# A change to a kernel

A Trainium2 kernel in raw Bass. Each change is traced through the code before it is run; then its result is given, and at the end why.

## The kernel

This version passes the check below. Parts that the changes do not touch are left out, as marked.

~~~python
import concourse.bass as bass
from concourse import mybir
from concourse.alu_op_type import AluOpType as ALU
from contextlib import ExitStack
F32 = mybir.dt.float32
BF16 = mybir.dt.bfloat16
F16 = mybir.dt.float16
I32 = mybir.dt.int32
U32 = mybir.dt.uint32
I8 = mybir.dt.int8
ACT = mybir.ActivationFunctionType
AX = mybir.AxisListType
P = 128
B, S, D = 4, 256, 256
TT = S // P
DC = D // P
H0, KV0, HD0 = 32, 8, 8
H1, KV1, HD1 = 16, 4, 16
VD = KV0 * HD0
HEADS, WIDTH = (H0, H1), (HD0, HD1)
PARTS = 3
PAIRS = [(a, c) for a in range(PARTS) for c in range(PARTS)]
MAX_AT = P - PARTS
CLEARED_FROM = 64
LANE, SLOPE, FIRST = 32, 1, 2
WIN, LEAD = 32, HD0 + 1
QUAD = P // WIN
QUADS = (H0 // QUAD, H1 // QUAD)
UNITS = (H0, QUADS[1] * 3)
IN_HALF = ((H0 // 2, H0 // 2), (QUADS[1], 2 * QUADS[1]))
AT_ONCE = 2
OUT_BLOCKS = 4
PRODUCTS = tuple(n // AT_ONCE for n in UNITS)
FIRST_HALF = tuple(n // AT_ONCE for n, _ in IN_HALF)
CROSS, PRIV = 1024, 128
CB = CROSS // P
FH, TOP, NK, KD = 8, 8, 45, 64
NH = FH // 2
ROW = PRIV + D
FIRST_HEADS = 3
GROUPS = TT * FH
HALF = TOP // 2
ON_DVE = (3, 3, 3, 5)
ON_PE_MOST = TOP - min(ON_DVE)
RING, PROBS, BANKS = 8, 4, 5
FACTORS = 4
HEAD_SETS = [(0, 0, FH), (1, 0, FH), (0, 0, 1), (0, 1, FIRST_HEADS), (0, FIRST_HEADS, FH)]
TOPS = [(b, n) for b in range(B) for n in ((2, 3, 4, 1) if b == 0 else (0, 1))]
LN_EPS = 1e-5
Q_EPS = 1e-7
ROUND = 1.5 * 2.0 ** 23
RSQRT_SEED = float(0x5F3759DF)
NEWTON = 3
MASKED = -3.0e38
PE_PLAN = """
    fold:0.0 norm0:0.0 up:0.0 up:0.1 up:0.2 up:0.3 fold:0.1 norm0:0.1 down:0.0 sim:0.0 up:0.4 up:0.5 up:0.6 up:0.7 qkv0:0.0
    down:0.1 keep:0.0 sim:0.1 add:0.0 add:0.1 max0:0.0 max0:0.1 max0:0.2 max0:0.3 max0:0.4 max0:0.5 add:0.2 max0:0.6 max0:0.7
    max0:0.8 add:0.3 max0:0.9 max0:0.10 max0:0.11 max0:0.12 max0:0.13 max0:0.14 max0:0.15 max0:0.16 add:0.4 max0:0.17 max0:0.18
    max0:0.19 max0:0.20 max0:0.21 norm0:1.1 add:0.5 up:1.4 up:1.5 up:1.6 up:1.7 add:0.6 max0:0.22 max0:0.23 max0:0.24 max0:0.25
    max0:0.26 max0:0.27 add:0.7 down:1.1 max0:0.28 max0:0.29 max0:0.30 max0:0.31 keep:1.0 add:0.8 sim:1.0 nm0:0.0 sim:1.1
    sc0:0.0 sc0:0.1 sc0:0.2 sc0:0.3 sc0:0.4 add:0.9 pv0:0.0 pv0:0.1 sc0:0.5 sc0:0.6 sc0:0.7 sc0:0.8 sc0:0.9 pv0:0.2 sc0:0.10
    sc0:0.11 pv0:0.3 sc0:0.12 sc0:0.13 pv0:0.4 sc0:0.14 sc0:0.15 add:0.10 pv0:0.5 pv0:0.6 sc0:0.16 sc0:0.17 sc0:0.18 sc0:0.19
    pv0:0.7 sc0:0.20 pv0:0.8 sc0:0.21 sc0:0.22 add:0.11 pv0:0.9 pv0:0.10 sc0:0.23 sc0:0.24 sc0:0.25 sc0:0.26 sc0:0.27 pv0:0.11
    sc0:0.28 pv0:0.12 sc0:0.29 sc0:0.30 sc0:0.31 pv0:0.13 add:0.12 pv0:0.14 pv0:0.15 add:0.13 ctx0:0.0 qkv0:1.0 flip0:0.0
    norm0:2.1 add:0.14 proj0:0.0 up:2.4 up:2.5 up:2.6 up:2.7 add:0.15 down:2.1 max0:1.0 add:0.16 max0:1.1 max0:1.2 max0:1.3
    max0:1.4 max0:1.5 add:0.17 max0:1.6 max0:1.7 max0:1.8 max0:1.9 max0:1.10 add:0.18 max0:1.11 max0:1.12 max0:1.13 max0:1.14
    max0:1.15 max0:1.16 max0:1.17 max0:1.18 add:0.19 max0:1.19 max0:1.20 max0:1.21 max0:1.22 max0:1.23 max0:1.24 max0:1.25
    max0:1.26 add:0.20 sim:2.0 max0:1.27 max0:1.28 max0:1.29 max0:1.30 max0:1.31 keep:2.0 norm1:0.0 qkv1:0.0 add:0.21 qkv1:0.1
    qkv1:0.2 sim:2.1 max1:0.0 nm0:1.0 max1:0.1 add:0.22 sc0:1.0 sc0:1.1 sc0:1.2 sc0:1.3 sc0:1.4 add:0.23 pv0:1.0 pv0:1.1 sc0:1.5
    sc0:1.6 sc0:1.7 sc0:1.8 sc0:1.9 pv0:1.2 sc0:1.10 sc0:1.11 pv0:1.3 sc0:1.12 add:0.24 pv0:1.4 pv0:1.5 sc0:1.13 sc0:1.14
    sc0:1.15 sc0:1.16 sc0:1.17 pv0:1.6 sc0:1.18 sc0:1.19 pv0:1.7 sc0:1.20 sc0:1.21 add:0.25 pv0:1.8 pv0:1.9 sc0:1.22 sc0:1.23
    sc0:1.24 sc0:1.25 pv0:1.10 sc0:1.26 sc0:1.27 pv0:1.11 sc0:1.28 sc0:1.29 pv0:1.12 sc0:1.30 sc0:1.31 pv0:1.13 nm1:0.0 add:0.26
    pv0:1.14 pv0:1.15 max1:0.2 ctx0:1.0 turnq:0.0 add:0.27 flip0:1.0 qkv0:2.0 proj0:1.0 norm0:3.1 add:0.28 up:3.4 up:3.5 up:3.6
    up:3.7 add:0.29 max1:0.3 max1:0.4 down:3.1 max0:2.0 max0:2.1 max0:2.2 max0:2.3 add:0.30 max0:2.4 max0:2.5 max0:2.6 max0:2.7
    max0:2.8 add:0.31 max0:2.9 max0:2.10 max0:2.11 max0:2.12 max0:2.13 max0:2.14 max0:2.15 max0:2.16 max0:2.17 max0:2.18
    max0:2.19 max0:2.20 max0:2.21 max0:2.22 max0:2.23 max0:2.24 max0:2.25 add:0.32 add:0.33 max0:2.26 max0:2.27 max0:2.28
    max0:2.29 max0:2.30 add:0.34 max0:2.31 sim:3.0 max1:0.5 quant:0.0 keep:3.0 nm0:2.0 add:0.35 sc1:0.0 sc1:0.1 nm1:0.1 pv1:0.0
    sim:3.1 pv1:0.1 sc1:0.2 add:0.36 ctx1:0.0 pv1:0.2 sc1:0.3 sc1:0.4 sc1:0.5 sc0:2.0 pv1:0.3 add:0.37 sc0:2.1 sc0:2.2 sc0:2.3
    sc0:2.4 pv1:0.4 pv1:0.5 sc0:2.5 pv0:2.0 sc0:2.6 add:0.38 pv0:2.1 pv0:2.2 sc0:2.7 sc0:2.8 sc0:2.9 sc0:2.10 sc0:2.11 pv0:2.3
# ... lines 80 to 100 stand in the diff
    up:0.7 init:0.1 qkv0:0.0 down:0.1 texp:0.3 keep:0.0 init:0.2 sim:0.1 texp:0.4 tanh:0.0 diag:0.0 tanh:0.1 diag:0.1 texp:0.1
    tanh:0.2 diag:0.2 tanh:0.3 diag:0.3 tanh:0.4 diag:0.4 tanh:0.5 diag:0.5 norm0:1.1 tanh:0.6 diag:0.6 up:1.4 up:1.5 up:1.6
    tanh:0.7 up:1.7 diag:0.7 tanh:0.8 gate:0.0 down:1.1 diag:0.8 keep:1.0 sim:1.0 nm0:0.0 tanh:0.9 sim:1.1 diag:0.9 sc0:0.0
    sc0:0.1 sc0:0.2 sc0:0.3 texp:1.0 sc0:0.4 sc0:0.5 tanh:0.10 sc0:0.6 sc0:0.7 sc0:0.8 sc0:0.9 sc0:0.10 diag:0.10 sc0:0.11
    sc0:0.12 sc0:0.13 tanh:0.11 sc0:0.14 sc0:0.15 sc0:0.16 sc0:0.17 diag:0.11 sc0:0.18 sc0:0.19 sc0:0.20 sc0:0.21 ev0:0.0
    texp:1.1 sc0:0.22 tanh:0.12 sc0:0.23 sc0:0.24 sc0:0.25 sc0:0.26 sc0:0.27 diag:0.12 sc0:0.28 tanh:0.13 sc0:0.29 sc0:0.30
    sc0:0.31 diag:0.13 ev0:0.1 tanh:0.14 diag:0.14 flip0:0.0 qkv0:1.0 norm0:2.1 tanh:0.15 proj0:0.0 up:2.4 diag:0.15 up:2.5
    up:2.6 tanh:0.16 up:2.7 diag:0.16 gate:0.1 down:2.1 tanh:0.17 diag:0.17 tanh:0.18 diag:0.18 tanh:0.19 diag:0.19 tanh:0.20
    diag:0.20 sim:2.0 tanh:0.21 keep:2.0 norm1:0.0 diag:0.21 qkv1:0.0 qkv1:0.1 tanh:0.22 qkv1:0.2 sim:2.1 diag:0.22 texp:2.0
    nm0:1.0 tanh:0.23 diag:0.23 sc0:1.0 sc0:1.1 sc0:1.2 sc0:1.3 sc0:1.4 sc0:1.5 tanh:0.24 sc0:1.6 sc0:1.7 gate:1.0 diag:0.24
    sc0:1.8 sc0:1.9 sc0:1.10 sc0:1.11 sc0:1.12 sc0:1.13 tanh:0.25 sc0:1.14 sc0:1.15 sc0:1.16 diag:0.25 sc0:1.17 sc0:1.18
    sc0:1.19 ev0:1.0 texp:2.1 sc0:1.20 sc0:1.21 tanh:0.26 sc0:1.22 sc0:1.23 sc0:1.24 sc0:1.25 sc0:1.26 sc0:1.27 diag:0.26
    sc0:1.28 sc0:1.29 sc0:1.30 sc0:1.31 ev0:1.1 tanh:0.27 diag:0.27 turnq:0.0 tanh:0.28 flip0:1.0 diag:0.28 qkv0:2.0 proj0:1.0
    norm0:3.1 tanh:0.29 diag:0.29 up:3.4 up:3.5 up:3.6 tanh:0.30 up:3.7 diag:0.30 down:3.1 tanh:0.31 diag:0.31 tanh:0.32
    diag:0.32 tanh:0.33 diag:0.33 gate:1.1 tanh:0.34 diag:0.34 sim:3.0 tanh:0.35 quant:0.0 keep:3.0 diag:0.35 nm0:2.0 sc1:0.0
    tanh:0.36 sc1:0.1 sc1:0.2 sc1:0.3 texp:3.0 diag:0.36 sim:3.1 ev1:0.0 sc1:0.4 sc1:0.5 tanh:0.37 sc1:0.6 sc1:0.7 diag:0.37
    sc1:0.8 sc1:0.9 sc1:0.10 sc1:0.11 tanh:0.38 sc0:2.0 sc0:2.1 diag:0.38 sc0:2.2 sc0:2.3 sc0:2.4 sc0:2.5 ev1:0.1 out1:0.0
    texp:3.1 tanh:0.39 sc0:2.6 sc0:2.7 sc0:2.8 sc0:2.9 diag:0.39 sc0:2.10 sc0:2.11 sc0:2.12 sc0:2.13 sc0:2.14 sc0:2.15 tanh:0.40
    sc0:2.16 sc0:2.17 gate:2.0 diag:0.40 sc0:2.18 sc0:2.19 sc0:2.20 tanh:0.41 sc0:2.21 diag:0.41 sc0:2.22 sc0:2.23 sc0:2.24
    sc0:2.25 sc0:2.26 tanh:0.42 sc0:2.27 sc0:2.28 sc0:2.29 diag:0.42 sc0:2.30 ev0:2.0 sc0:2.31 norm1:1.0 ev0:2.1 tanh:0.43
    qkv1:1.0 diag:0.43 qkv0:3.0 qkv1:1.1 qkv1:1.2 flip1:0.0 tanh:0.44 diag:0.44 tanh:0.45 flip0:2.0 diag:0.45 proj0:2.0
    tanh:0.46 diag:0.46 tanh:0.47 diag:0.47 tanh:0.48 diag:0.48 tanh:0.49 diag:0.49 turnq:1.0 tanh:0.50 gate:2.1 diag:0.50
    nm0:3.0 tanh:0.51 diag:0.51 quant:1.0 sc0:3.0 sc0:3.1 sc0:3.2 sc0:3.3 out1:1.0 sc0:3.4 sc0:3.5 sc0:3.6 sc0:3.7 sc0:3.8
    sc0:3.9 sc0:3.10 sc0:3.11 tanh:0.52 sc0:3.12 sc0:3.13 diag:0.52 sc0:3.14 sc0:3.15 sc0:3.16 sc0:3.17 tanh:0.53 sc0:3.18
    ev0:3.0 diag:0.53 sc0:3.19 sc0:3.20 sc0:3.21 sc0:3.22 sc0:3.23 sc0:3.24 sc0:3.25 tanh:0.54 sc0:3.26 sc0:3.27 sc0:3.28
    sc0:3.29 diag:0.54 sc0:3.30 sc0:3.31 ev0:3.1 sc1:1.0 sc1:1.1 tanh:0.55 sc1:1.2 sc1:1.3 norm1:2.0 diag:0.55 ev1:1.0 gate:3.0
    sc1:1.4 sc1:1.5 sc1:1.6 sc1:1.7 tanh:0.56 diag:0.56 sc1:1.8 sc1:1.9 sc1:1.10 sc1:1.11 ev1:1.1 tanh:0.57 qkv1:2.0 diag:0.57
    qkv1:2.1 qkv1:2.2 flip0:3.0 tanh:0.58 proj0:3.0 diag:0.58 flip1:1.0 tanh:0.59 diag:0.59 tanh:0.60 diag:0.60 sc1:2.0 sc1:2.1
    sc1:2.2 sc1:2.3 turnq:2.0 tanh:0.61 ev1:2.0 quant:2.0 diag:0.61 sc1:2.4 sc1:2.5 out1:2.0 sc1:2.6 tanh:0.62 sc1:2.7 sc1:2.8
    sc1:2.9 diag:0.62 sc1:2.10 sc1:2.11 norm1:3.0 ev1:2.1 tanh:0.63 qkv1:3.0 diag:0.63 qkv1:3.1 gate:3.1 flip1:2.0 norm1:3.1
    qkv1:3.2 qkv1:3.3 turnq:3.0 sc1:3.0 sc1:3.1 turnq:3.1 quant:3.0 sc1:3.2 quant:3.1 sc1:3.3 out1:3.0 sc1:3.4 sc1:3.5 out1:3.1
    ev1:3.0 sc1:3.6 sc1:3.7 sc1:3.8 sc1:3.9 flip1:3.0 sc1:3.10 sc1:3.11 ev1:3.1 flip1:3.1
"""
# ... lines 134 to 140 stand in the diff
    max0:0.24 max0:0.25 max0:0.26 max0:0.27 dots:0.8 mix:0.0 zs:0.8 max0:0.28 acc:0.8 max0:0.29 max0:0.30 max0:0.31 nm0:0.0
    dots:0.9 topv:1.0 zs:0.9 topi:1.0 acc:0.9 topp:1.0 dots:0.10 topl:1.0 zs:0.10 topv:1.1 acc:0.10 dots:0.11 topw:1.0 topi:1.1
    zs:0.11 topp:1.1 acc:0.11 dots:0.12 topl:1.1 zs:0.12 dots:0.13 acc:0.12 topw:1.1 zs:0.13 norm0:2.1 acc:0.13 dots:0.14
    over0:0.0 over0:0.1 zs:0.14 acc:0.14 dots:0.15 split0:1.0 zs:0.15 res0:0.0 acc:0.15 hs:2.4 dots:0.16 hs:2.5 hs:2.6 zs:0.16
    mix:0.1 acc:0.16 hs:2.7 res0:0.1 norm1:0.0 dots:0.17 max0:1.0 zs:0.17 acc:0.17 max0:1.1 max0:1.2 dots:0.18 max0:1.3 max0:1.4
    zs:0.18 max0:1.5 acc:0.18 max0:1.6 max0:1.7 max0:1.8 max0:1.9 max0:1.10 dots:0.19 max0:1.11 max0:1.12 zs:0.19 max0:1.13
    acc:0.19 max0:1.14 max0:1.15 max0:1.16 max0:1.17 max0:1.18 dots:0.20 max0:1.19 max0:1.20 zs:0.20 max0:1.21 acc:0.20
    max0:1.22 max0:1.23 max0:1.24 max0:1.25 max0:1.26 dots:0.21 max0:1.27 max0:1.28 topv:2.0 zs:0.21 max0:1.29 acc:0.21
# ... lines 149 to 169 stand in the diff
    acc:0.59 fin1:1.0 dots:0.60 res0:3.0 max1:2.8 zs:0.60 max1:2.9 acc:0.60 max1:2.10 max1:2.11 round1:2.0 dots:0.61 nm1:2.0
    zs:0.61 acc:0.61 lift1:2.1 over1:2.0 out1:2.0 dots:0.62 norm1:3.0 zs:0.62 acc:0.62 dots:0.63 zs:0.63 acc:0.63 over1:2.1
    mix:3.1 max1:3.0 res0:3.1 max1:3.1 max1:3.2 max1:3.3 norm1:3.1 fin1:2.0 lift1:3.0 round1:3.0 round1:3.1 max1:3.4 max1:3.5
    max1:3.6 max1:3.7 nm1:3.0 max1:3.8 max1:3.9 max1:3.10 lift1:3.1 max1:3.11 out1:3.0 nm1:3.1 out1:3.1 lift1:3.2 over1:3.0
    fin1:3.0 over1:3.1 fin1:3.1
"""
SP_PLAN = """
    x:0.0 weights:0.0 weights:0.1 weights:0.2 weights:0.3 ones:0.0 res:0.0 x:1.0 store0:0.0 stack0:0.0 x:2.0 x:3.0 store0:1.0
    stack0:1.0 res:1.0 store0:2.0 stack0:2.0 res:2.0 store0:3.0 stack0:3.0 out:0.0 res:3.0 out:1.0 out:2.0 out:3.0 out:3.1
"""
PER_BATCH = {"norm0": 1, "up": CB // 2, "down": 1, "fold": 4, "sim": 2 * TT, "keep": 1, "qkv0": 2, "max0": H0, "nm0": 1,
             "ctx0": TT, "flip0": 1, "proj0": 1, "norm1": 1, "qkv1": 3, "turnq": 1, "quant": 1, "max1": UNITS[1], "nm1": TT,
             "sc0": UNITS[0], "sc1": UNITS[1], "ctx1": TT, "flip1": 1, "proj1": 1}
PER_CALL = dict({k: 1 for k in PER_BATCH}, fold=2, sim=2, qkv0=2, ctx0=TT, max1=2, sc1=2)
def pair_of(n):
    return n // 4, n % 4 // 2, n % 2
def quad_of(n):
    if n < QUADS[1]:
        return n, 0, 0
    k = n - QUADS[1]
    return 2 * (k // 4) + k % 2, 1, k % 4 // 2
def block_of(a):
    return slice(HD0 * PARTS * a, HD0 * PARTS * (a + 1))
def lanes_of(b, n):
    if n == 0:
        return 0, slice(0, P), QUADS[1]
    if b < B - 1:
        return 1, slice(0, P), UNITS[1]
    return 1, slice(P // 2 * (n - 1), P // 2 * n), QUADS[1] * (n + 1)
def first_tiles(b, n):
    return slice(n, n + 1) if b == 0 else slice(0, TT)
def first_columns(b, n):
    at = first_tiles(b, n)
    return slice(P * at.start, P * at.stop)
def tiles_of(b, n):
    return slice(0, TT) if b < B - 1 else slice(n, n + 1)
def columns_of(b, n):
    at = tiles_of(b, n)
    return slice(P * at.start, P * at.stop)
def projections(b, n):
    return 3 * (b + 1) if b < B - 1 else 3 * b + 2 * (n + 1)
def lane(u):
    return slice(LANE * u, LANE * (u + 1))
def read(plan):
    calls = []
    for word in plan.split():
        stage, at = word.split(":")
        b, n = at.split(".")
        calls.append((stage, int(b), int(n)))
    return calls
def before(calls, users):
    last, found = None, {}
    for call in calls:
        if call[0] in users:
            found[call], last = last, call
    return found
class Turns:
    def __init__(self, calls):
        self.bank, self.earlier, order = {}, {}, []
        for stage, b, n in calls:
            for k in range(PER_CALL.get(stage, 0)):
                use = stage, PER_BATCH[stage] * b + PER_CALL[stage] * n + k
                self.bank[use] = len(order) % BANKS
                self.earlier[use] = order[-BANKS] if len(order) >= BANKS else None
                order.append(use)
class Chain:
    def __init__(self, eng, sem):
        self.eng, self.sem, self.n = eng, sem, 0
    def mark(self, ins):
        self.n += 1
        ins.then_inc(self.sem, 1)
    def settle(self, but=0):
        self.eng.wait_ge(self.sem, self.n - but)
    def link(self, ins):
        self.mark(ins)
        self.settle()
def half_at(g, half):
    n = 2 * g + half
    return n % RING, n // RING, divmod(n - RING, 2) if n >= RING else None
def top_count(b, t):
# ... lines 250 to 253 left out
def build(nc, x, consts, w, tab, out):
    ctx = ExitStack()
    with ctx:
# ... lines 257 to 266 left out
        scored = [(int(s[2]), UNITS[int(s[2])] * b + PER_CALL[s] * m + k) for s, b, m in PE if s in ("sc0", "sc1")
# ... lines 268 to 315 left out
        topi = sb("topi", [P, 2, FH, TOP], U32)
# ... lines 317 to 336 left out
        zs = sb("zs", [P, FACTORS, TOP])
        diag = sb("diag", [P, 2, ON_PE_MOST, P])
        acc = sb("acc", [P, 2, TT, D])
# ... lines 340 to 363 left out
        hs = sb("hs", [P, CB, S])
# ... lines 365 to 387 left out
        drained = {k: sem(f"drained_{k}") for k in PER_BATCH if k not in ("ctx0", "ctx1", "sc0", "sc1")}
        drained["ctx0"], drained["ctx1"] = heads_ready
        drained["sc0"], drained["sc1"] = exp_done = [sem("exp0_done"), sem("exp1_done")]
# ... lines 391 to 396 left out
        scores_ready = [filled["sc0"], filled["sc1"]]
# ... lines 398 to 507 left out
        def _(pe):
            mm = nc.tensor.matmul
            tr = nc.tensor.transpose
            handed = before(PE, ("pv0", "pv1"))
# ... lines 512 to 521 left out
            def norm0(b, n):
# ... lines 523 to 525 left out
                flip_tiles(bank("norm0", b + n), xn, full(ident), first_tiles(b, n)).then_inc(filled["norm0"], 1)
            def up(b, j):
                n, m = divmod(j, CB // 2)
                at = first_columns(b, n)
                if m == 0:
                    pe.wait_ge(drained["norm0"], b + n + 1)
# ... lines 532 to 535 left out
                ps = bank("up", CB // 2 * b + j)[:, :].rearrange("p (a t) -> p a t", t=S)
# ... lines 537 to 540 left out
                ins.then_inc(filled["up"], 1)
            def down(b, n):
                at = first_columns(b, n)
                ps = bank("down", b + n)
                for cb in range(CB):
                    if cb % 2 == 0:
                        pe.wait_ge(hs_ready, CB // 2 * (b + n) + cb // 2 + 1)
                    ins = mm(ps[:, at], wdown[:, cb, :], hs[:, cb, at], start=(cb == 0), stop=(cb == CB - 1))
                ins.then_inc(filled["down"], 1)
# ... lines 550 to 557 left out
            def sim(b, t):
                if b == 0 and t == 0:
                    pe.wait_ge(drained["fold"], 4)
                if b == 0 or t == 0:
                    pe.wait_ge(drained["down"], b + 1 + (t if b == 0 else 1))
# ... lines 563 to 565 left out
            def keep(b, _):
                pe.wait_ge(drained["down"], b + 2)
# ... lines 568 to 581 left out
            def qkv0(b, _):
                if b == 0:
                    pe.wait_ge(att_in, ATT_IN)
                pe.wait_ge(drained["norm0"], b + 2)
                ps = bank("qkv0", 2 * b)
# ... lines 587 to 590 left out
                ins.then_inc(filled["qkv0"], 1)
                ps = bank("qkv0", 2 * b + 1)
                for c in range(DC):
                    mm(ps[:, 0:S], wk0[:, c, :], xnT[:, c, :], start=(c == 0), stop=(c == DC - 1))
                values_of(ps, wv0, xnT, bv0).then_inc(filled["qkv0"], 1)
            def norm1(b, n):
                pe.wait_ge(xn1_ready, b + n + 1)
                flip_tiles(bank("norm1", b + n), xn1, full(ident), tiles_of(b, n)).then_inc(filled["norm1"], 1)
            def qkv1(b, n):
# ... lines 600 to 604 left out
                pe.wait_ge(drained["norm1"], b + call + 1)
                ps = bank("qkv1", 3 * b + n)
# ... lines 607 to 617 left out
                ins.then_inc(filled["qkv1"], 1)
            def turnq(b, n):
# ... lines 620 to 622 left out
                flip_tiles(bank("turnq", b + n)[:, 0:S].bitcast(BF16), qb, full(identb), tiles_of(b, n)).then_inc(filled["turnq"], 1)
            def quant(b, n):
                if b == 0:
                    pe.wait_ge(halves, 3)
                pe.wait_ge(drained["turnq"], b + n + 1)
                ps = bank("quant", b + n)
# ... lines 629 to 632 left out
                ins.then_inc(filled["quant"], 1)
# ... lines 634 to 641 left out
            def max1(b, n):
                units = [quad_of(AT_ONCE * n + i) for i in range(AT_ONCE)]
                _, tq, tk = units[0]
                if n in (0, FIRST_HALF[1]):
                    if b == 0:
                        pe.wait_ge(halves, 2)
                    pe.wait_ge(drained["qkv1"], projections(b, tq))
                q, k = slice(tq * P, (tq + 1) * P), slice(tk * P, (tk + 1) * P)
                near = tq == tk
                to = [bank("max1", UNITS[1] * b + AT_ONCE * n + i) for i in range(AT_ONCE)]
# ... lines 652 to 654 left out
                for j in range(QUAD):
                    last = j == QUAD - 1
                    for ps, (u, _, _) in zip(to, units):
                        ins = mm(ps[:, j * P:(j + 1) * P], q1[lane(u), j, q], k1[lane(u), k], start=not near, stop=not near or last)
                        if last:
                            ins.then_inc(filled["max1"], 1)
            def nm0(b, _):
# ... lines 662 to 664 left out
                ps = bank("nm0", b)[:, 0:P].bitcast(BF16)
                for t in range(TT):
                    ins = tr(ps[0:PARTS * H0, t * P:(t + 1) * P], nparts[:, t, :, :].rearrange("p a h -> p (a h)"), full(identb))
                ins.then_inc(filled["nm0"], 1)
            def nm1(b, n):
                t, lanes, _ = lanes_of(b, n)
                if t == 0:
                    pe.wait_ge(drained["max1"], UNITS[1] * b + QUADS[1])
                else:
                    pe.wait_ge(nmax1_ready, b + n)
                ps = bank("nm1", TT * b + n)
                for j in range(QUAD):
                    ins = tr(ps[0:lanes.stop, j * P:(j + 1) * P], nwide[:, t, j, 0:lanes.stop], full(ident))
                ins.then_inc(filled["nm1"], 1)
# ... lines 679 to 687 left out
            def sc1(b, n):
                units = [quad_of(AT_ONCE * n + i) for i in range(AT_ONCE)]
                _, tq, tk = units[0]
                if n in (0, FIRST_HALF[1]):
                    pe.wait_ge(drained["nm1"], TT * b + tq + 1)
                elif b == B - 1 and n == FIRST_HALF[1] + QUADS[1] // AT_ONCE:
                    pe.wait_ge(drained["nm1"], TT * b + 3)
                q, k = slice(tq * P, (tq + 1) * P), slice(tk * P, (tk + 1) * P)
                near = tq == tk
                to = [bank("sc1", UNITS[1] * b + AT_ONCE * n + i)[:, :].rearrange("p (j q) -> p j q", q=P) for i in range(AT_ONCE)]
# ... lines 698 to 701 left out
            def outs_for(layer, b, n):
                half = int(n >= FIRST_HALF[layer])
                earlier = handed[("pv0", "pv1")[layer], b, 0]
# ... lines 705 to 708 left out
            def pv0(b, n):
                if n == 0:
                    pe.wait_ge(drained["qkv0"], 2 * (b + 1))
# ... lines 712 to 720 left out
            def pv1(b, n):
                if n in (0, FIRST_HALF[1]):
                    pe.wait_ge(drained["qkv1"], projections(b, n // FIRST_HALF[1]))
# ... lines 724 to 729 left out
            def ctx0(b, _):
                pe.wait_ge(ctx_in[0], 2 * (b + 1))
                for t in range(TT):
                    ps = bank("ctx0", TT * b + t)
                    for blk in range(OUT_BLOCKS):
                        ins = tr(ps[:, blk * P:(blk + 1) * P], ctxT[:, blk, t * P:(t + 1) * P], full(ident))
                    ins.then_inc(filled["ctx0"], 1)
            def ctx1(b, t):
                pe.wait_ge(ctx_in[1], 2 * b + t + 1)
                ps = bank("ctx1", TT * b + t)
# ... lines 740 to 742 left out
                ins.then_inc(filled["ctx1"], 1)
            def flip0(b, _):
                pe.wait_ge(heads_ready[0], TT * (b + 1))
                flip_tiles(bank("flip0", b), heads, full(ident)).then_inc(filled["flip0"], 1)
            def flip1(b, n):
                at = tiles_of(b, n)
                pe.wait_ge(heads_ready[1], TT * b + at.stop)
                flip_tiles(bank("flip1", b + n), heads, full(ident), at).then_inc(filled["flip1"], 1)
# ... lines 751 to 759 left out
            def proj0(b, _):
                if b == 0:
                    pe.wait_ge(late_in, LATE_IN)
                pe.wait_ge(drained["flip0"], b + 1)
                project(bank("proj0", b), wo0, bo0, slice(0, TT)).then_inc(filled["proj0"], 1)
            def proj1(b, n):
                pe.wait_ge(drained["flip1"], b + n + 1)
                project(bank("proj1", b + n), wo1, bo1, tiles_of(b, n)).then_inc(filled["proj1"], 1)
            def add(_, g):
# ... lines 769 to 772 left out
                for k in range(ON_DVE[b], TOP):
                    ins = mm(experts[:, s // FH, :], diag[:, g % 2, k - ON_DVE[b], :], rows[:, half_at(g, k // HALF)[0], k % HALF, PRIV:ROW],
                             start=(s % FH == 0 and k == ON_DVE[b]), stop=(s % FH == FH - 1 and k == TOP - 1))
                ins.then_inc(up_done, 1)
            stages = {"norm0": norm0, "up": up, "down": down, "fold": fold, "sim": sim, "keep": keep, "qkv0": qkv0,
                      "max0": max0, "nm0": nm0, "sc0": sc0, "pv0": pv0, "ctx0": ctx0, "flip0": flip0, "proj0": proj0,
                      "norm1": norm1, "qkv1": qkv1, "turnq": turnq, "quant": quant, "max1": max1, "nm1": nm1, "sc1": sc1,
                      "pv1": pv1, "ctx1": ctx1, "flip1": flip1, "proj1": proj1, "add": add}
# ... lines 781 to 783 left out
        def _(act):
            fn = nc.scalar.activation
            handed = before(ACTE, ("norm1", "flip0", "flip1"))
# ... lines 787 to 803 left out
            def norm0(b, n):
                at = first_columns(b, n)
                if b >= 1:
                    act.wait_ge(filled["up"], CB // 2 * (b + 1))
                    act.wait_ge(filled["qkv0"], 2 * b)
                ps = bank("norm0", b + n)[:, :].rearrange("p (c t) -> p c t", t=S)
                fn(xnT[:, :, at], ps[:, :, at], ACT.Copy).then_inc(drained["norm0"], 1)
            def up(b, j):
# ... lines 812 to 815 left out
                ps = bank("up", CB // 2 * b + j)[:, :].rearrange("p (a t) -> p a t", t=S)
                wait_from(act, hs_ready, CB // 2 * b + j - 1)
                if b >= 1 and m == 0:
                    act.wait_ge(filled["down"], b + 1)
                for a in range(2):
                    cb = 2 * m + a
                    fn(tanh_at(b, j)[:, a, :], ps[:, a, at], ACT.Tanh, bias=bup_half[:, cb:cb + 1], scale=0.5)
                    ins = fn(hs[:, cb, at], ps[:, a, at], ACT.Identity, bias=bup[:, cb:cb + 1])
                ins.then_inc(drained["up"], 1)
            def down(b, n):
# ... lines 826 to 828 left out
                ps = bank("down", b + n)
                wait_from(act, filled["sim"], 2 * TT * b)
                wait_from(act, filled["keep"], b)
                fn(h2T[:, at], ps[:, at], ACT.Identity, bias=bdown[:, 0:1], scale=0.5).then_inc(drained["down"], 1)
# ... lines 833 to 847 left out
            def qkv0(b, _):
# ... lines 849 to 851 left out
                ps = bank("qkv0", 2 * b)
# ... lines 853 to 859 left out
                ins.then_inc(drained["qkv0"], 1)
                ps = bank("qkv0", 2 * b + 1)
# ... lines 862 to 864 left out
                fn(v0at, ps[:, S:S + TT * VD].rearrange("p (t g d) -> p t g d", t=TT, d=HD0), ACT.Copy)\
                    .then_inc(drained["qkv0"], 1)
            def qkv1(b, n):
                ps = bank("qkv1", 3 * b + n)
# ... lines 869 to 884 left out
                ins.then_inc(drained["qkv1"], 1)
            def free_headsT(call):
                if call:
                    stage, b, n = call
                    reader, n = {"norm1": ("qkv1", projections(b, n)), "flip0": ("proj0", b + 1), "flip1": ("proj1", b + n + 1)}[stage]
# ... lines 890 to 894 left out
            def norm1(b, n):
                free_headsT(handed["norm1", b, n])
                copy_turned("norm1", b, n, x1T)
            def flip0(b, _):
                free_headsT(handed["flip0", b, 0])
                copy_out("flip0", b, headsT[:, :, :])
            def flip1(b, n):
                free_headsT(handed["flip1", b, n])
                copy_turned("flip1", b, n, headsT)
            def proj0(b, _):
                wait_from(act, x1_ready, TT * (b - 1))
                copy_out("proj0", b, proj[:, b % 2, :, :])
            def turnq(b, n):
                at = columns_of(b, n)
                ps = bank("turnq", b + n)[:, 0:S].bitcast(BF16).rearrange("p (c t) -> p c t", t=S)
                fn(qbT[:, :, at], ps[:, :, at], ACT.Copy).then_inc(drained["turnq"], 1)
            def quant(b, n):
                at = tiles_of(b, n)
                ps = bank("quant", b + n)[:, :].rearrange("p (t d) -> p t d", d=D)
                fn(qf[:, at, :], ps[:, at, :], ACT.Copy).then_inc(drained["quant"], 1)
            def out1(b, n):
# ... lines 916 to 919 left out
            def exponent(layer, n):
                at = nth[layer, n]
                ps = bank(("sc0", "sc1")[layer], n)
# ... lines 923 to 928 left out
            def sc1(b, m):
# ... lines 930 to 940 left out
            def nm0(b, _):
                wait_from(act, scores_ready[0], H0 * b)
                ps = bank("nm0", b)[:, 0:P].bitcast(BF16)
                wait_from(act, nmax_in, 16 * b)
                fn(full(nmaxT), ps[0:PARTS * H0, :], ACT.Copy).then_inc(drained["nm0"], 1)
                act.wait_ge(drained["nm0"], b + 1)
# ... lines 947 to 951 left out
            def tanh(_, g):
# ... lines 953 to 955 left out
            def diagonals(_, g):
# ... lines 957 to 959 left out
                for k in range(own, TOP):
                    ins = fn(diag[:, g % 2, k - own, :], ident[:, :], ACT.Copy, scale=zs[:, g % FACTORS, k:k + 1])
                ins.then_inc(diag_ready, 1)
            stages = {"init": init, "norm0": norm0, "up": up, "down": down, "fold": fold, "sim": sim, "keep": keep, "texp": texp,
                      "qkv0": qkv0, "qkv1": qkv1, "norm1": norm1, "flip0": flip0, "flip1": flip1, "proj0": proj0,
                      "turnq": turnq, "quant": quant, "out1": out1, "sc0": sc0, "sc1": sc1, "ev0": ev0, "ev1": ev1,
                      "nm0": nm0, "gate": gate, "tanh": tanh, "diag": diagonals}
# ... lines 967 to 969 left out
        def _(dve):
            v = nc.vector
            c = Chain(dve, chain)
            handed = before(DVE, ("over0", "over1"))
# ... lines 974 to 993 left out
            def norm0(b, n):
# ... lines 995 to 1001 left out
            def hidden(b, j):
                n, m = divmod(j, CB // 2)
                dve.wait_ge(drained["up"], CB // 2 * b + j + 1)
                to = hs[:, 2 * m:2 * m + 2, first_columns(b, n)]
# ... lines 1006 to 1017 left out
            def top_index(b, n):
                t, first, end = HEAD_SETS[n]
                for half in range(2):
                    for h in range(first, end):
                        ins = v.max_index(topi[:, half, h, :], top[:, half, h, :], half_scores(t, half, h))
# ... lines 1023 to 1040 left out
            def top_lookup(b, n):
# ... lines 1042 to 1048 left out
                views = [(slice(0, 2 * FH), full(bestij).rearrange("p a h k -> p (a h) k"), full(topi).rearrange("p a h k -> p (a h) k"),
                          full(picked).rearrange("p a n -> p (a n)"))] if whole else \
                    [(slice(FH * a + first, FH * a + end), bestij[:, a, hd, :], topi[:, a, hd, :], picked[:, a, TOP * first:TOP * end])
# ... lines 1052 to 1073 left out
            def split0(b, _):
                hot_free()
                dve.wait_ge(drained["qkv0"], 2 * (b + 1))
# ... lines 1077 to 1085 left out
            def dots(_, g):
# ... lines 1087 to 1108 left out
            def add_up(_, g):
# ... lines 1110 to 1115 left out
                for k in range(own):
                    row, factor, total = rows[:, half_at(g, k // HALF)[0], k % HALF, PRIV:ROW], zs[:, r, k:k + 1], acc[:, k % 2, t, :]
# ... lines 1118 to 1131 left out
            def max1(b, m):
                u, tq, tk = quad_of(m)
                wait_from(dve, filled["nm1"], TT * (b - 1) + tq + 1 if b else 0)
                dve.wait_ge(filled["max1"], UNITS[1] * b + m + 1)
                ps = turn[turns.bank["max1", UNITS[1] * b + m]]
                to = nmaxd[:, :, u] if tk else nlanes[:, tq, :, u, 0]
                v.tensor_reduce(to, ps[:, :].rearrange("p (j k) -> p j k", k=P), AX.X, ALU.max, negate=True)\
                    .then_inc(drained["max1"], 1)
            def nm0(b, _):
                less = nrest
                dve.wait_ge(drained["max0"], H0 * (b + 1))
                wait_from(dve, filled["nm0"], b)
# ... lines 1144 to 1147 left out
            def nm1(b, n):
                _, lanes, units = lanes_of(b, n + 1)
                u = slice(lanes.start // LANE, lanes.stop // LANE)
                dve.wait_ge(drained["max1"], UNITS[1] * b + units)
                v.tensor_tensor(nlanes[:, 1, :, u, 0], nlanes[:, 1, :, u, 0], nmaxd[:, :, u], ALU.min).then_inc(nmax1_ready, 1)
            def lift1(b, n):
                t, lanes, units = lanes_of(b, n)
                dve.wait_ge(filled["nm1"], TT * b + n + 1)
                dve.wait_ge(filled["max1"], UNITS[1] * b + units)
                ps = turn[turns.bank["nm1", TT * b + n]]
                to = q1[lanes, :, t * P:(t + 1) * P]
                v.tensor_tensor(to, to, ps[lanes, :].rearrange("p (j q) -> p j q", q=P), ALU.add).then_inc(drained["nm1"], 1)
            def over(layer, b, t):
                stage, heads_of, d = ("ctx0", "ctx1")[layer], HEADS[layer], WIDTH[layer]
                earlier = handed[("over0", "over1")[layer], b, t]
# ... lines 1163 to 1174 left out
            def over0(b, t):
                over(0, b, t)
            def over1(b, t):
                over(1, b, t)
            def mix(b, t):
                dve.wait_ge(acc_done, GROUPS * b + FH * (t + 1))
                c.link(v.tensor_tensor(acc[:, 0, t, :], acc[:, 0, t, :], acc[:, 1, t, :], ALU.add))
                dve.wait_ge(up_done, GROUPS * b + FH * (t + 1))
                v.tensor_tensor(mixed[:, :], acc[:, 0, t, :], experts[:, t, :], ALU.add).then_inc(mixed_ready, 1)
            def res0(b, t):
# ... lines 1185 to 1187 left out
                if t == 0:
                    dve.wait_ge(drained["proj0"], b + 1)
# ... lines 1190 to 1192 left out
            def norm1(b, n):
# ... lines 1194 to 1196 left out
            def round1(b, n):
# ... lines 1198 to 1202 left out
                dve.wait_ge(filled["norm1"], b + n + 1)
# ... lines 1204 to 1208 left out
            def out1(b, n):
# ... lines 1210 to 1212 left out
                dve.wait_ge(drained["quant"], b + n + 1)
# ... lines 1214 to 1218 left out
            def fin1(b, n):
# ... lines 1220 to 1223 left out
                dve.wait_ge(filled["proj1"], b + n + 1)
                ps = turn[turns.bank["proj1", b + n]][:, :].rearrange("p (t d) -> p t d", d=D)
                v.scalar_tensor_tensor(gate1[:, at, :], gate1[:, at, :], 0.5, ps[:, at, :], ALU.mult, ALU.mult)\
                    .then_inc(drained["proj1"], 1)
                dve.wait_ge(drained["proj1"], b + n + 1)
                v.tensor_tensor(gate1[:, at, :], x1[:, b % 2, at, :], gate1[:, at, :], ALU.add).then_inc(y_ready, 1)
            stages = {"norm0": norm0, "hs": hidden, "topv": top_values, "topi": top_index, "topp": top_pairs, "topl": top_lookup,
                      "topw": top_weights, "split0": split0, "dots": dots, "zs": factors, "acc": add_up,
                      "max0": max0, "max1": max1, "nm0": nm0, "nm1": nm1, "lift1": lift1, "over0": over0, "over1": over1, "mix": mix,
                      "res0": res0, "norm1": norm1, "round1": round1, "out1": out1, "fin1": fin1}
# ... lines 1234 to 1302 left out
~~~

## The check

Each version is built for the chip and then run in the instruction-level simulator with its race detector on. The run must end, and the outputs must be finite and agree with the reference within bounds. A version can fail by a data race, a semaphore race, a deadlock, NaN or inf, wrong values, a read of memory that it has not written, or a refusal by the build. The simulator fills memory that was never written with NaN and refuses most reads of bytes that still belong to an earlier tile. The race detector takes semaphore waits and drains, with what follows from them, as order. Queue order serves between TensorE's matmuls and transposes, except in the row-tile case below; on another engine it does not order a compute instruction's write after an earlier compute instruction's read, whatever the distance. It also counts as data races, when nothing orders them, two engines on one PSUM bank and 32-partition quadrant, reads included; two matmuls from different row tiles of one tiling mode into one bank and quadrant; and two Pool instructions in which different Q7 cores both read or both write the same 16 partitions, the cores being counted from each operand's start partition. A wait on an engine's compute instruction covers its earlier compute instructions. Most reads of SBUF or PSUM bytes last written under another tensor's name are refused, padding included.

## Change 1, to the kernel above

~~~diff
--- before.py
+++ after.py
@@ -80,21 +80,22 @@
     sc0:2.12 pv0:2.4 sc0:2.13 sc0:2.14 add:0.39 pv0:2.5 pv0:2.6 sc0:2.15 sc0:2.16 sc0:2.17 sc0:2.18 sc0:2.19 pv0:2.7 sc0:2.20
     sc0:2.21 pv0:2.8 sc0:2.22 add:0.40 pv0:2.9 pv0:2.10 sc0:2.23 sc0:2.24 sc0:2.25 add:0.41 pv0:2.11 pv0:2.12 sc0:2.26 sc0:2.27
     sc0:2.28 sc0:2.29 sc0:2.30 sc0:2.31 pv0:2.13 ctx1:0.1 pv0:2.14 norm1:1.0 add:0.42 pv0:2.15 qkv1:1.0 qkv0:3.0 qkv1:1.1
-    add:0.43 qkv1:1.2 flip1:0.0 ctx0:2.0 max1:1.0 proj1:0.0 max1:1.1 flip0:2.0 add:0.44 proj0:2.0 max1:1.2 max0:3.0 max0:3.1
-    max0:3.2 add:0.45 max0:3.3 max0:3.4 max0:3.5 max0:3.6 max0:3.7 add:0.46 max0:3.8 max0:3.9 max0:3.10 max0:3.11 max0:3.12
-    max0:3.13 max0:3.14 max0:3.15 max0:3.16 max0:3.17 max0:3.18 max0:3.19 max0:3.20 max0:3.21 max0:3.22 max0:3.23 add:0.47
-    max0:3.24 max0:3.25 max0:3.26 max0:3.27 max0:3.28 max0:3.29 max0:3.30 max0:3.31 nm1:1.0 turnq:1.0 max1:1.3 add:0.48 add:0.49
-    max1:1.4 add:0.50 nm0:3.0 max1:1.5 quant:1.0 sc0:3.0 sc0:3.1 sc0:3.2 add:0.51 sc0:3.3 sc0:3.4 pv0:3.0 sc0:3.5 sc0:3.6
-    sc0:3.7 pv0:3.1 sc0:3.8 sc0:3.9 pv0:3.2 sc0:3.10 sc0:3.11 pv0:3.3 sc0:3.12 sc0:3.13 pv0:3.4 sc0:3.14 sc0:3.15 pv0:3.5
-    sc0:3.16 sc0:3.17 pv0:3.6 sc0:3.18 add:0.52 pv0:3.7 pv0:3.8 sc0:3.19 sc0:3.20 sc0:3.21 sc0:3.22 sc0:3.23 add:0.53 pv0:3.9
-    pv0:3.10 sc0:3.24 sc0:3.25 sc0:3.26 sc0:3.27 pv0:3.11 sc0:3.28 pv0:3.12 sc0:3.29 sc0:3.30 sc0:3.31 pv0:3.13 nm1:1.1 pv0:3.14
-    add:0.54 pv0:3.15 sc1:1.0 sc1:1.1 norm1:2.0 ctx0:3.0 pv1:1.0 pv1:1.1 add:0.55 sc1:1.2 sc1:1.3 sc1:1.4 pv1:1.2 pv1:1.3
-    sc1:1.5 add:0.56 pv1:1.4 pv1:1.5 qkv1:2.0 qkv1:2.1 qkv1:2.2 add:0.57 flip0:3.0 max1:2.0 proj0:3.0 ctx1:1.0 ctx1:1.1 max1:2.1
-    add:0.58 max1:2.2 flip1:1.0 nm1:2.0 max1:2.3 proj1:1.0 add:0.59 max1:2.4 max1:2.5 sc1:2.0 add:0.60 sc1:2.1 pv1:2.0 turnq:2.0
-    pv1:2.1 quant:2.0 nm1:2.1 ctx1:2.0 add:0.61 sc1:2.2 sc1:2.3 sc1:2.4 pv1:2.2 sc1:2.5 pv1:2.3 norm1:3.0 pv1:2.4 add:0.62
-    pv1:2.5 qkv1:3.0 qkv1:3.1 ctx1:2.1 add:0.63 max1:3.0 max1:3.1 flip1:2.0 proj1:2.0 nm1:3.0 norm1:3.1 qkv1:3.2 qkv1:3.3
-    turnq:3.0 sc1:3.0 turnq:3.1 max1:3.2 max1:3.3 max1:3.4 max1:3.5 nm1:3.1 quant:3.0 pv1:3.0 sc1:3.1 quant:3.1 sc1:3.2 nm1:3.2
-    pv1:3.1 sc1:3.3 pv1:3.2 ctx1:3.0 sc1:3.4 pv1:3.3 flip1:3.0 sc1:3.5 pv1:3.4 proj1:3.0 pv1:3.5 ctx1:3.1 flip1:3.1 proj1:3.1
+    add:0.43 qkv1:1.2 flip1:0.0 ctx0:2.0 max1:1.0 proj1:0.0 max1:1.1 flip0:2.0 add:0.44 proj0:2.0 max1:1.2 max1:1.3 max1:1.4
+    max1:1.5 max0:3.0 max0:3.1 max0:3.2 add:0.45 max0:3.3 max0:3.4 max0:3.5 max0:3.6 max0:3.7 add:0.46 max0:3.8 max0:3.9
+    max0:3.10 max0:3.11 max0:3.12 max0:3.13 max0:3.14 max0:3.15 max0:3.16 max0:3.17 max0:3.18 max0:3.19 max0:3.20 max0:3.21
+    max0:3.22 max0:3.23 add:0.47 max0:3.24 max0:3.25 max0:3.26 max0:3.27 max0:3.28 max0:3.29 max0:3.30 max0:3.31 nm1:1.0
+    turnq:1.0 add:0.48 add:0.49 add:0.50 nm0:3.0 quant:1.0 sc0:3.0 sc0:3.1 sc0:3.2 add:0.51 sc0:3.3 sc0:3.4 pv0:3.0 sc0:3.5
+    sc0:3.6 sc0:3.7 pv0:3.1 sc0:3.8 sc0:3.9 pv0:3.2 sc0:3.10 sc0:3.11 pv0:3.3 sc0:3.12 sc0:3.13 pv0:3.4 sc0:3.14 sc0:3.15
+    pv0:3.5 sc0:3.16 sc0:3.17 pv0:3.6 sc0:3.18 add:0.52 pv0:3.7 pv0:3.8 sc0:3.19 sc0:3.20 sc0:3.21 sc0:3.22 sc0:3.23 add:0.53
+    pv0:3.9 pv0:3.10 sc0:3.24 sc0:3.25 sc0:3.26 sc0:3.27 pv0:3.11 sc0:3.28 pv0:3.12 sc0:3.29 sc0:3.30 sc0:3.31 pv0:3.13 nm1:1.1
+    pv0:3.14 add:0.54 pv0:3.15 sc1:1.0 sc1:1.1 norm1:2.0 ctx0:3.0 pv1:1.0 pv1:1.1 add:0.55 sc1:1.2 sc1:1.3 sc1:1.4 pv1:1.2
+    pv1:1.3 sc1:1.5 add:0.56 pv1:1.4 pv1:1.5 qkv1:2.0 qkv1:2.1 qkv1:2.2 add:0.57 flip0:3.0 max1:2.0 proj0:3.0 ctx1:1.0 ctx1:1.1
+    max1:2.1 add:0.58 max1:2.2 flip1:1.0 nm1:2.0 max1:2.3 proj1:1.0 add:0.59 max1:2.4 max1:2.5 sc1:2.0 add:0.60 sc1:2.1 pv1:2.0
+    turnq:2.0 pv1:2.1 quant:2.0 nm1:2.1 ctx1:2.0 add:0.61 sc1:2.2 sc1:2.3 sc1:2.4 pv1:2.2 sc1:2.5 pv1:2.3 norm1:3.0 pv1:2.4
+    add:0.62 pv1:2.5 qkv1:3.0 qkv1:3.1 ctx1:2.1 add:0.63 max1:3.0 max1:3.1 flip1:2.0 proj1:2.0 nm1:3.0 norm1:3.1 qkv1:3.2
+    qkv1:3.3 turnq:3.0 sc1:3.0 turnq:3.1 max1:3.2 max1:3.3 max1:3.4 max1:3.5 nm1:3.1 quant:3.0 pv1:3.0 sc1:3.1 quant:3.1 sc1:3.2
+    nm1:3.2 pv1:3.1 sc1:3.3 pv1:3.2 ctx1:3.0 sc1:3.4 pv1:3.3 flip1:3.0 sc1:3.5 pv1:3.4 proj1:3.0 pv1:3.5 ctx1:3.1 flip1:3.1
+    proj1:3.1
 """
 ACT_PLAN = """
     fold:0.0 norm0:0.0 init:0.0 up:0.0 up:0.1 up:0.2 up:0.3 fold:0.1 norm0:0.1 down:0.0 sim:0.0 up:0.4 up:0.5 up:0.6 texp:0.2
@@ -134,7 +135,7 @@
 DVE_PLAN = """
     norm0:0.0 norm0:0.1 hs:0.0 hs:0.1 hs:0.2 hs:0.3 topv:0.2 topi:0.2 hs:0.4 topp:0.2 hs:0.5 topl:0.2 hs:0.6 topv:0.3 topw:0.2
     hs:0.7 topi:0.3 topp:0.3 topl:0.3 topv:0.4 topw:0.3 topi:0.4 topp:0.4 dots:0.0 topl:0.4 zs:0.0 topv:0.1 acc:0.0 split0:0.0
-    dots:0.1 topw:0.4 topi:0.1 zs:0.1 topp:0.1 acc:0.1 dots:0.2 topl:0.1 zs:0.2 max0:0.0 acc:0.2 dots:0.3 max0:0.1 max0:0.2
+    dots:0.1 topw:0.4 topi:0.1 zs:0.1 topp:0.1 acc:0.1 topl:0.1 dots:0.2 zs:0.2 max0:0.0 acc:0.2 dots:0.3 max0:0.1 max0:0.2
     zs:0.3 max0:0.3 acc:0.3 max0:0.4 max0:0.5 max0:0.6 max0:0.7 max0:0.8 dots:0.4 max0:0.9 max0:0.10 zs:0.4 max0:0.11 acc:0.4
     max0:0.12 max0:0.13 max0:0.14 max0:0.15 max0:0.16 topw:0.1 dots:0.5 norm0:1.1 zs:0.5 max0:0.17 acc:0.5 max0:0.18 max0:0.19
     dots:0.6 max0:0.20 max0:0.21 zs:0.6 acc:0.6 hs:1.4 dots:0.7 hs:1.5 hs:1.6 zs:0.7 acc:0.7 max0:0.22 hs:1.7 max0:0.23
@@ -149,21 +150,21 @@
     max0:1.30 topi:2.0 dots:0.22 max0:1.31 topp:2.0 zs:0.22 nm0:1.0 acc:0.22 dots:0.23 max1:0.0 max1:0.1 max1:0.2 zs:0.23
     max1:0.3 acc:0.23 topl:2.0 dots:0.24 mix:1.0 topw:2.0 zs:0.24 round1:0.0 acc:0.24 topv:2.1 dots:0.25 topi:2.1 zs:0.25
     topp:2.1 acc:0.25 dots:0.26 topl:2.1 zs:0.26 topw:2.1 acc:0.26 norm0:3.1 dots:0.27 lift1:0.0 zs:0.27 max1:0.4 acc:0.27
-    over0:1.0 over0:1.1 dots:0.28 max1:0.5 zs:0.28 acc:0.28 dots:0.29 split0:2.0 zs:0.29 res0:1.0 acc:0.29 hs:3.4 dots:0.30
-    hs:3.5 hs:3.6 zs:0.30 acc:0.30 hs:3.7 max1:0.6 max1:0.7 max1:0.8 max1:0.9 dots:0.31 max0:2.0 max0:2.1 max0:2.2 max0:2.3
-    zs:0.31 acc:0.31 max0:2.4 max0:2.5 max0:2.6 max0:2.7 max0:2.8 dots:0.32 max0:2.9 max0:2.10 zs:0.32 max0:2.11 acc:0.32
-    max0:2.12 max0:2.13 max0:2.14 max0:2.15 max0:2.16 max0:2.17 dots:0.33 max0:2.18 max0:2.19 zs:0.33 max0:2.20 acc:0.33 mix:1.1
-    max0:2.21 max0:2.22 max0:2.23 res0:1.1 max0:2.24 dots:0.34 max0:2.25 zs:0.34 acc:0.34 max0:2.26 max0:2.27 max0:2.28
-    max0:2.29 max0:2.30 dots:0.35 max0:2.31 topv:3.0 zs:0.35 nm0:2.0 acc:0.35 max1:0.10 max1:0.11 topi:3.0 dots:0.36 nm1:0.0
-    topp:3.0 zs:0.36 lift1:0.1 acc:0.36 topl:3.0 dots:0.37 over1:0.0 topw:3.0 zs:0.37 topv:3.1 acc:0.37 dots:0.38 topi:3.1
-    zs:0.38 out1:0.0 acc:0.38 topp:3.1 dots:0.39 topl:3.1 zs:0.39 norm1:1.0 acc:0.39 dots:0.40 mix:2.0 topw:3.1 zs:0.40 acc:0.40
+    over0:1.0 over0:1.1 dots:0.28 max1:0.5 zs:0.28 acc:0.28 dots:0.29 split0:2.0 zs:0.29 res0:1.0 acc:0.29 hs:3.4 hs:3.5 hs:3.6
+    hs:3.7 max1:0.6 max1:0.7 dots:0.30 zs:0.30 acc:0.30 max1:0.8 max1:0.9 dots:0.31 max0:2.0 max0:2.1 max0:2.2 max0:2.3 zs:0.31
+    acc:0.31 max0:2.4 max0:2.5 max0:2.6 max0:2.7 max0:2.8 dots:0.32 max0:2.9 max0:2.10 zs:0.32 max0:2.11 acc:0.32 max0:2.12
+    max0:2.13 max0:2.14 max0:2.15 max0:2.16 max0:2.17 dots:0.33 max0:2.18 max0:2.19 zs:0.33 max0:2.20 acc:0.33 mix:1.1 max0:2.21
+    max0:2.22 max0:2.23 res0:1.1 max0:2.24 dots:0.34 max0:2.25 zs:0.34 acc:0.34 max0:2.26 max0:2.27 max0:2.28 max0:2.29
+    max0:2.30 dots:0.35 max0:2.31 topv:3.0 zs:0.35 nm0:2.0 acc:0.35 max1:0.10 max1:0.11 topi:3.0 dots:0.36 nm1:0.0 topp:3.0
+    zs:0.36 lift1:0.1 acc:0.36 topl:3.0 dots:0.37 over1:0.0 topw:3.0 zs:0.37 topv:3.1 acc:0.37 dots:0.38 topi:3.1 zs:0.38
+    out1:0.0 acc:0.38 topp:3.1 dots:0.39 topl:3.1 zs:0.39 norm1:1.0 acc:0.39 dots:0.40 mix:2.0 topw:3.1 zs:0.40 acc:0.40
     dots:0.41 zs:0.41 acc:0.41 dots:0.42 zs:0.42 acc:0.42 over1:0.1 dots:0.43 zs:0.43 acc:0.43 split0:3.0 dots:0.44 over0:2.0
-    over0:2.1 zs:0.44 max1:1.0 acc:0.44 max1:1.1 dots:0.45 fin1:0.0 zs:0.45 max1:1.2 acc:0.45 max1:1.3 round1:1.0 res0:2.0
-    max0:3.0 max0:3.1 max0:3.2 dots:0.46 max1:1.4 max1:1.5 zs:0.46 acc:0.46 max0:3.3 max0:3.4 max0:3.5 max0:3.6 max0:3.7
-    dots:0.47 max0:3.8 max0:3.9 max0:3.10 max0:3.11 max0:3.12 max0:3.13 max0:3.14 max0:3.15 max0:3.16 max0:3.17 zs:0.47
-    max0:3.18 acc:0.47 max0:3.19 dots:0.48 max0:3.20 max0:3.21 zs:0.48 max0:3.22 acc:0.48 dots:0.49 max0:3.23 max0:3.24 zs:0.49
-    max0:3.25 acc:0.49 max0:3.26 max0:3.27 max0:3.28 max0:3.29 max0:3.30 dots:0.50 mix:2.1 max0:3.31 zs:0.50 lift1:1.0 acc:0.50
-    res0:2.1 nm0:3.0 max1:1.6 max1:1.7 dots:0.51 max1:1.8 max1:1.9 zs:0.51 max1:1.10 acc:0.51 max1:1.11 out1:1.0 nm1:1.0
+    over0:2.1 zs:0.44 max1:1.0 acc:0.44 max1:1.1 fin1:0.0 max1:1.2 max1:1.3 round1:1.0 res0:2.0 max1:1.4 max1:1.5 max1:1.6
+    max1:1.7 dots:0.45 zs:0.45 acc:0.45 max1:1.8 max1:1.9 max1:1.10 max1:1.11 max0:3.0 max0:3.1 max0:3.2 dots:0.46 zs:0.46
+    acc:0.46 max0:3.3 max0:3.4 max0:3.5 max0:3.6 max0:3.7 dots:0.47 max0:3.8 max0:3.9 max0:3.10 max0:3.11 max0:3.12 max0:3.13
+    max0:3.14 max0:3.15 max0:3.16 max0:3.17 zs:0.47 max0:3.18 acc:0.47 max0:3.19 dots:0.48 max0:3.20 max0:3.21 zs:0.48 max0:3.22
+    acc:0.48 dots:0.49 max0:3.23 max0:3.24 zs:0.49 max0:3.25 acc:0.49 max0:3.26 max0:3.27 max0:3.28 max0:3.29 max0:3.30
+    dots:0.50 mix:2.1 max0:3.31 zs:0.50 lift1:1.0 acc:0.50 res0:2.1 nm0:3.0 dots:0.51 zs:0.51 acc:0.51 out1:1.0 nm1:1.0
     norm1:2.0 dots:0.52 zs:0.52 acc:0.52 dots:0.53 zs:0.53 acc:0.53 dots:0.54 zs:0.54 acc:0.54 lift1:1.1 dots:0.55 zs:0.55
     acc:0.55 over0:3.0 over0:3.1 mix:3.0 dots:0.56 zs:0.56 acc:0.56 dots:0.57 zs:0.57 acc:0.57 dots:0.58 max1:2.0 max1:2.1
     zs:0.58 over1:1.0 acc:0.58 over1:1.1 max1:2.2 max1:2.3 max1:2.4 dots:0.59 lift1:2.0 max1:2.5 max1:2.6 zs:0.59 max1:2.7
~~~

### Trace

1. The diff, hunk by hunk.
- PE plan: `max1:1.3`, `max1:1.4` and `max1:1.5` move up to follow `max1:1.2`, ahead of `max0:3.0` and `nm1:1.0`. The rest is rewrapping. It touches the five-bank rotation, `filled["max1"]`, `q1` and `k1`.
- DVE plan, start: `topl:0.1` moves ahead of `dots:0.2`.
- DVE plan, middle: `dots:0.30`, `zs:0.30`, `acc:0.30` move behind `hs:3.5 hs:3.6 hs:3.7 max1:0.6 max1:0.7`.
- DVE plan, later: `dots:0.45`, `zs:0.45`, `acc:0.45` move behind `fin1:0.0`, `max1:1.2` to `max1:1.7`, `round1:1.0` and `res0:2.0`. `max1:1.8` to `1.11` move ahead of `max0:3.0`.
- ACT_PLAN and SP_PLAN are not altered. No buffer or shape changes.

2. PE banks around the moved calls. `self.bank[use] = len(order) % BANKS` with BANKS = 5, and `earlier` is the use five back. From `proj1:0.0` the uses are: proj1:0.0, u2, u3, flip0:2, proj0:2, u4, u5, u6, u7, u8, u9, u10, u11, max0:3.0 and on. So u4 follows proj1:0.0 in its bank, u5 follows u2, u6 follows u3, u7 follows flip0:2, u8 follows proj0:2, u9 follows u4, u10 follows u5, u11 follows u6, and max0:3.0 follows u7. DVE drains u4 to u11 before `max0:3.0` in the new plan, in the same order as PE fills them. By itself this rotation is consistent on PE and DVE.

3. Does an earlier `max1` half read `q1` while `lift1:1.0` writes it? QUADS[1] = 4, UNITS[1] = 12, FIRST_HALF[1] = 4 // 2 = 2. Calls 2 to 5 have tq = 1, so they read columns 128 to 255 of `q1`. `lift1:1.0` has t = 0 and writes columns 0 to 127. `lift1:1.1` waits `filled["max1"]` at 12 + 12 = 24, that is, every unit of batch 1. No overlap.

4. Are `nlanes` and `nmaxd` free for the earlier DVE `max1:1.4` onwards? `wait_from(dve, filled["nm1"], TT * (b - 1) + tq + 1 if b else 0)` gives 2 for tq = 1, so PE's `nm1:0.1` has completed, and that call waits `nmax1_ready` at 0 + 1, the increment of DVE's `nm1:0.0`, which read `nmaxd`. The write after read is ordered through PE. `nm1:1.0` on PE reads t = 0, while tq = 1 units write `nlanes[:, 1, ...]` or `nmaxd`. Closed.

5. `topl:0.1` ahead of `dots:0.2`: it follows `topi:0.1` and `topp:0.1` on DVE as before, so its inputs are still produced earlier. The waits of `top_lookup` stand in omitted lines; on the printed lines nothing it needs is moved behind it.

6. Middle DVE hunk. New order: `res0:1.0 acc:0.29 hs:3.4 hs:3.5 hs:3.6 hs:3.7 max1:0.6 max1:0.7 dots:0.30 zs:0.30`. The printed line of `hidden` is `dve.wait_ge(drained["up"], CB // 2 * b + j + 1)`, with CB = 8. For `hs:3.4` it is 17, for `hs:3.5` 18, for `hs:3.6` 19, for `hs:3.7` 4 * 3 + 7 + 1 = 20. ACT raises `drained["up"]` once per `up` call: eight in batch 0, four each in batches 1 to 3, 20 in all. The twentieth is `up:3.7`.

7. Where is `up:3.7` on ACT? The unchanged plan reads `norm0:3.1 tanh:0.29 diag:0.29 up:3.4 up:3.5 up:3.6 tanh:0.30 up:3.7 diag:0.30 down:3.1`. So `tanh:0.30` stands ahead of `up:3.7`. Can ACT pass `tanh:0.30` before DVE's `dots:0.30`? The body of `tanh` (lines 953 to 955) is left out. It is the gate step between `dots:g` and `zs:g`; both plans keep the chain dots, tanh, zs, diag for each g, and each engine runs its own list in program order. A `tanh:0.30` that did not wait for group 30's dots would take values not yet formed.

8. The cycle with that dependence: DVE stops in `hs:3.7` with `drained["up"]` at 19, needing 20. ACT stops in `tanh:0.30`, waiting for `dots:0.30`, which DVE issues only after `hs:3.7`, `max1:0.6` and `max1:0.7`. Neither moves. In the old order `dots:0.30` stood between `hs:3.4` and `hs:3.5`, so ACT could pass `tanh:0.30` and reach `up:3.7`.

9. Does anything else raise `drained["up"]` to 20? PE only fills, and the printed ACT `up` ends with `ins.then_inc(drained["up"], 1)` once. `wait_ge` on 20 has no other feeder in the printed code. The cycle stays.

10. Later DVE hunk, same pattern. `res0:2.0` runs `if t == 0: dve.wait_ge(drained["proj0"], b + 1)`, that is, 3, given by ACT's `proj0:2.0`. ACT has `tanh:0.45 flip0:2.0 diag:0.45 proj0:2.0`. `diagonals` reads `scale=zs[:, g % FACTORS, k:k + 1]`, so `diag:0.45` needs DVE's `zs:0.45`, now after `res0:2.0`. DVE waits for `proj0:2.0` behind `diag:0.45`, and ACT waits for `dots:0.45` and `zs:0.45` behind `res0:2.0`. A second cycle, independent of the first; also `fin1:0.0` ahead of `dots:0.45` is harmless, since `proj1:0.0` needs only `flip1:0.0`, which ACT drains before `tanh:0.44`.

11. Weighing. The moved PE calls, their banks and the SBUF rewrites close. The two DVE moves put a wait on ACT work ahead of the very producer that ACT stands waiting for. The first is met at `hs:3.7` against `tanh:0.30`, on every schedule, since both queues are in program order; the second would follow at `res0:2.0`. The wait inside `tanh` and `diag` is unprinted, but the data flow demands it. The forecast is a hang.

Verdict before the run: it deadlocks (chance of passing: 3 in 100).

### Result

The version deadlocked.

~~~text
DeadlockException: Deadlock detected!
simulate(): machine quiescent with 9 timeline(s) still parked — deadlock:
  Core 0: DVE waits for ACT, ACT waits for DVE.
  Core 0: DVE is stuck at I-7576 (TensorScalarPtr, kernel.py:1007): drained_up (Sem140) is 19 and must be >= 20. ACT I-5154 (Activation, kernel.py:824) would add 1, but comes 5 instructions after I-5148, where ACT is stuck.
  Core 0: ACT is stuck at I-5148 (Activation, kernel.py:956): za_ready (Sem177) is 30 and must be >= 31. DVE I-7593 (TensorTensor, kernel.py:1104) would add 1, but comes 20 instructions after I-7576, where DVE is stuck; 33 more instructions would add to it.
  Core 0: PL is stuck at I-1080 (EventSemaphore, just before kernel.py:504): acc_done (Sem182) is 30 and must be >= 31. DVE I-7602 (TensorScalarPtr, kernel.py:1124) would add 1, but comes 26 instructions after I-7576, where DVE is stuck; 33 more instructions would add to it.
  Core 0: SP is stuck at I-129 (DMACopy, kernel.py:450): x1_ready (Sem192) is 3 and must be >= 4. DVE I-7731 (TensorTensor, kernel.py:1193) would add 1, but comes 130 instructions after I-7576, where DVE is stuck; 4 more instructions would add to it.
  Core 0: PE is stuck at I-2950 (EventSemaphore, just before kernel.py:549): drained_up (Sem140) is 19 and must be >= 20. ACT I-5154 (Activation, kernel.py:824) would add 1, but comes 5 in
~~~

## Trying a fix

Steps 6 to 8 found it: DVE at `hs:3.7` holds `drained_up` 19 of 20; ACT in `tanh:0.30` holds `za_ready` 30 of 31. `dots:0.30` must precede `hs:3.7`. Step 10's cycle also needs `dots:0.45 zs:0.45` ahead of `res0:2.0`; elsewhere the moves can stay.

~~~diff
--- before.py
+++ after.py
@@ -152,5 +152,5 @@
     topp:2.1 acc:0.25 dots:0.26 topl:2.1 zs:0.26 topw:2.1 acc:0.26 norm0:3.1 dots:0.27 lift1:0.0 zs:0.27 max1:0.4 acc:0.27
     over0:1.0 over0:1.1 dots:0.28 max1:0.5 zs:0.28 acc:0.28 dots:0.29 split0:2.0 zs:0.29 res0:1.0 acc:0.29 hs:3.4 hs:3.5 hs:3.6
-    hs:3.7 max1:0.6 max1:0.7 dots:0.30 zs:0.30 acc:0.30 max1:0.8 max1:0.9 dots:0.31 max0:2.0 max0:2.1 max0:2.2 max0:2.3 zs:0.31
+    dots:0.30 hs:3.7 max1:0.6 max1:0.7 zs:0.30 acc:0.30 max1:0.8 max1:0.9 dots:0.31 max0:2.0 max0:2.1 max0:2.2 max0:2.3 zs:0.31
     acc:0.31 max0:2.4 max0:2.5 max0:2.6 max0:2.7 max0:2.8 dots:0.32 max0:2.9 max0:2.10 zs:0.32 max0:2.11 acc:0.32 max0:2.12
     max0:2.13 max0:2.14 max0:2.15 max0:2.16 max0:2.17 dots:0.33 max0:2.18 max0:2.19 zs:0.33 max0:2.20 acc:0.33 mix:1.1 max0:2.21
@@ -160,6 +160,6 @@
     out1:0.0 acc:0.38 topp:3.1 dots:0.39 topl:3.1 zs:0.39 norm1:1.0 acc:0.39 dots:0.40 mix:2.0 topw:3.1 zs:0.40 acc:0.40
     dots:0.41 zs:0.41 acc:0.41 dots:0.42 zs:0.42 acc:0.42 over1:0.1 dots:0.43 zs:0.43 acc:0.43 split0:3.0 dots:0.44 over0:2.0
-    over0:2.1 zs:0.44 max1:1.0 acc:0.44 max1:1.1 fin1:0.0 max1:1.2 max1:1.3 round1:1.0 res0:2.0 max1:1.4 max1:1.5 max1:1.6
-    max1:1.7 dots:0.45 zs:0.45 acc:0.45 max1:1.8 max1:1.9 max1:1.10 max1:1.11 max0:3.0 max0:3.1 max0:3.2 dots:0.46 zs:0.46
+    over0:2.1 zs:0.44 max1:1.0 acc:0.44 max1:1.1 fin1:0.0 max1:1.2 max1:1.3 round1:1.0 dots:0.45 zs:0.45 res0:2.0 max1:1.4 max1:1.5
+    max1:1.6 max1:1.7 acc:0.45 max1:1.8 max1:1.9 max1:1.10 max1:1.11 max0:3.0 max0:3.1 max0:3.2 dots:0.46 zs:0.46
     acc:0.46 max0:3.3 max0:3.4 max0:3.5 max0:3.6 max0:3.7 dots:0.47 max0:3.8 max0:3.9 max0:3.10 max0:3.11 max0:3.12 max0:3.13
     max0:3.14 max0:3.15 max0:3.16 max0:3.17 zs:0.47 max0:3.18 acc:0.47 max0:3.19 dots:0.48 max0:3.20 max0:3.21 zs:0.48 max0:3.22
~~~

`hs:3.6` needs only `up:3.6`, ahead of `tanh:0.30`, so `dots:0.30` can release ACT to `up:3.7`. `dots:0.45` and `zs:0.45` release `flip0:2.0`, `diag:0.45` and `proj0:2.0`; PE then reaches the moved `max1` calls. No count or buffer changes. The remaining risk is an unprinted wait in `round1` or `fin1`, or a race in the moved `max1` calls that the hang hid. The printed waits make a pass likely. Chance of passing: 87 in 100.

The patched version passed the check.

The run confirms that the patched order ends without a hang or race in the simulator; it was not run on a chip. It cures the fault and gives up only the late places of `dots:0.30`, `dots:0.45` and `zs:0.45`. "`dots:0.30` must precede `hs:3.7`" holds for the ACT plan as it stands. By the printed waits, ACT's `up:3.7` ahead of `tanh:0.30` would break the first cycle too, since `hs:3.5` supplies its `hs_ready` of 18; part of `up` is left out. The group 45 hunk was not tested alone.

## Why change 1 failed

The deciding rule comes from the code: each engine issues its list in order and stops at an unmet wait. Before the change `dots:0.30` stood between `hs:3.4` and `hs:3.5`, so ACT could pass `tanh:0.30`. The Trainium skill's hang guide names unsatisfiable semaphore waits as a cause of hangs, so a chip would hang too.

The trace in hindsight. The forecast was right. Step 8 decided it, with step 6 giving 20 and step 7 placing `up:3.7` behind `tanh:0.30`; these hold. Step 11 counts only two cycles and misses a third, which comes from the DVE order and not from the moved PE calls or their banks. PE issues units 4 to 7 behind `proj0:2.0`, whose printed wait needs ACT's `flip0:2.0`, and that stands behind `tanh:0.45`. The failing plan has DVE's `max1:1.4` to `max1:1.7` ahead of `dots:0.45`, which is one more cycle at group 45. It was not reached.

Step 7 rested on the left-out body of `tanh`; the message confirms the dependence. Step 10 rested on the left-out waits of `tanh` and `diag`. Its second cycle was not reached either; the patched version has neither, since `dots:0.45` and `zs:0.45` now precede `res0:2.0` and `max1:1.4`. Step 5 leaned on the left-out lines of `top_lookup`. The patched version keeps that move and the PE moves of steps 2 to 4, and its pass settles those for the simulator.

To carry over. When a per-engine plan moves a consumer's wait ahead of a producer call on the same engine, find the increment it awaits in the other engine's plan and check that nothing ahead of it there waits, directly or through a further engine, on the call that was just pushed back.
